# GRU over 32 steps followed by a top-4 mixture-of-experts layer

A Trainium2 kernel in raw Bass, and a series of changes to it. Each change is traced through the code, then its result is given.

The kernel runs 32 recurrent steps in eight chunks of four. For each step the tensor engine sums the bias, input and hidden products in one of two PSUM banks, `gates[t % 2]`, and the scalar and vector engines turn them into the next hidden state. Between steps, `filler` on the tensor engine and `slot` on the vector engine carry the expert layer for earlier chunks: router logits, top-4 selection, gated units, mixing, and the down projection with its residual. Gpsimd prepares the selector and identity constants and computes low-order parts of split operands, while the sync queue issues most loads and all stores. The engines have separate instruction streams, and counted semaphores such as `const_ready`, `bias_step`, `x_turned` and `mix_step` order them.

## The inputs

The reference program's inputs, by name, type and shape:

~~~text
x: float32 [32, 32, 256]
cond_2048: float32 [32, 256]
L0_cond_W_ih: float32 [256, 768]
L0_cond_W_hh: float32 [256, 768]
L0_cond_b_ih: float32 [768]
L0_cond_b_hh: float32 [768]
L0_ffn_w_router: float32 [256, 128]
L0_ffn_w_gate: float32 [256, 1024]
L0_ffn_w_up: float32 [256, 1024]
L0_ffn_w_down: float32 [128, 256]
L0_ffn_amplitudes: float32 [128, 8, 2]
L0_ffn_expert_scale: float32 [128]
L0_ffn_shared_w_gate: float32 [256, 256]
L0_ffn_shared_w_up: float32 [256, 256]
L0_ffn_shared_w_down: float32 [256, 256]
~~~

## The kernel

This version passes the check below. Parts that the changes do not touch are left out, as marked.

~~~python
from contextlib import ExitStack
import concourse.bass as bass
from concourse import mybir
F32 = mybir.dt.float32
F32R = mybir.dt.float32r
BF16 = mybir.dt.bfloat16
ALU = mybir.AluOpType
ACT = mybir.ActivationFunctionType
B, T, D = 32, 32, 256
P = 128
Q = 32
NJ = P // Q
FJ = D // NJ
KB = D // P
TC = P // B
NC = T // TC
E, K, I = 128, 8, 128
TOPK, EPS = 4, 1e-8
UW = 256
NU = K * I // UW + 1
RING = 2
NB = 3
LOWEST, HIGHEST = -3.0e38, 3.0e38
FIRST = 2
HN, R, Z, IN = 0, FJ, 2 * FJ, 3 * FJ
HALF = 3 * FJ
GI = 2 * HALF + FJ
WARM = 40
def build(nc, x, cond, w_ih, w_hh, b_ih, b_hh, w_router, w_gate, w_up, w_down, amplitudes, expert_scale,
          sw_gate, sw_up, sw_down, out):
    with ExitStack() as ctx:
        def sb(name, shape, dt=F32):
            return ctx.enter_context(nc.sbuf_tensor(name, shape, dt))
        def bank(name):
            return ctx.enter_context(nc.psum_tensor(name, [P, 512], F32))
        def sem(name):
            return ctx.enter_context(nc.semaphore(name))
        whh = sb("whh", [P, KB, 3 * D])
        wih = sb("wih", [P, KB, 3 * D])
        wraw = sb("wraw", [P, KB, 2, UW * NU])
        whi = sb("whi", [P, KB, 2, UW * NU], F32R)
# ... lines 42 to 46 left out
        dlo_w = sb("dlo_w", [P, 3, D], F32R)
        bi4 = sb("bi4", [NJ, 3, FJ])
        bh4 = sb("bh4", [NJ, 3, FJ])
        bsum = sb("bsum", [NJ, 3, 4 * FJ])
        bpart = sb("bpart", [NJ, 3, 4 * FJ], BF16)
        bias3 = sb("bias3", [P, 4 * FJ], BF16)
        empty = sb("empty", [P, 2 * P], BF16)
        pick4 = sb("pick4", [NJ, NJ, Q])
        pick = sb("pick", [P, NJ, Q], BF16)
        pick_tok = sb("pick_tok", [P, NJ, P], BF16)
        ident = sb("ident", [P, P])
        ident_r = sb("ident_r", [P, P], F32R)
        wih_hi = sb("wih_hi", [P, KB, 3 * D], F32R)
        wih_lo = sb("wih_lo", [P, KB, 3 * D], F32R)
        amp = sb("amp", [P, K, 2])
        amp2 = sb("amp2", [P, K, 2])
        pk = sb("pk", [P, K])
        psum_k = sb("psum_k", [P, 1])
        prec = sb("prec", [P, 1])
        scale_e = sb("scale_e", [P, 1])
        mix = sb("mix", [P, K])
        xj = sb("xj", [P, T, FJ])
        xT = sb("xT", [P, T, FJ])
        xtok = sb("xtok", [P, NC, D])
        h0 = sb("h0", [P, FJ])
        x_hi = sb("x_hi", [P, 2, KB, B, TC], F32R)
        x_lo = sb("x_lo", [P, 2, KB, B, TC], F32R)
# ... lines 74 to 83 left out
        pre = sb("pre", [P, FJ])
        sc_mul = sb("sc_mul", [P, FJ, 2])
        sc_add = sb("sc_add", [P, FJ, 2])
        sc_out = sb("sc_out", [P, FJ, 2])
# ... lines 88 to 90 left out
        shared = sb("shared", [P, 2, 2 * I])
        lx = sb("lx", [P, E + TOPK])
        v8 = sb("v8", [P, 8])
        keys = sb("keys", [P, 8])
        negmax = sb("negmax", [P, 1])
        ex = sb("ex", [P, E])
        exsum = sb("exsum", [P, 1])
        marked = sb("marked", [P, E + TOPK])
        em = sb("em", [P, E])
        sum4 = sb("sum4", [P, 1])
# ... lines 101 to 103 left out
        coef = sb("coef", [P, 2, K])
        qc = sb("qc", [P, K * I])
        half = sb("half", [P, 4 * I])
        quarter = sb("quarter", [P, 2 * I])
        mixed = sb("mixed", [P, I])
        dhi = sb("dhi", [P, 2, 3, P], F32R)
        dlo = sb("dlo", [P, 2, 3, P], F32R)
        ot = sb("ot", [P, 2, D])
        gates = [bank("gates0"), bank("gates1")]
        unit_bank = [bank(f"unit{n}") for n in range(NB)]
        route = bank("route")
        turned = bank("turned")
        down = bank("down")
        gi_bank = [turned, down]
        LOGITS, EMT, COEF = slice(0, 2 * E), slice(2 * E, 3 * E), slice(3 * E, 3 * E + K)
        last_turned, last_down = gates[1], gates[0]
        ld_bias = sem("ld_bias")
        ld_wih = [sem(f"ld_wih{s}") for s in range(KB)]
        ld_whh = [sem(f"ld_whh{s}") for s in range(KB)]
        ld_h0 = sem("ld_h0")
        ld_x0 = sem("ld_x0")
        ld_x1 = sem("ld_x1")
        ld_x2 = sem("ld_x2")
        ld_xtok = sem("ld_xtok")
        ld_mix = sem("ld_mix")
        ld_routed = sem("ld_routed")
        ld_shared = sem("ld_shared")
        ld_router = sem("ld_router")
        ld_down = sem("ld_down")
        zeroed = sem("zeroed")
        const_ready = sem("const_ready")
        ident_ready = sem("ident_ready")
        wih_split = sem("wih_split")
        xhi_ready = sem("xhi_ready")
        xlo_ready = sem("xlo_ready")
        gi_psum = sem("gi_psum")
        bias_tok_psum = sem("bias_tok_psum")
        bias_tok_ready = sem("bias_tok_ready")
        gi_biased = sem("gi_biased")
        gi_hi = sem("gi_hi")
        gi_lo = sem("gi_lo")
        gi_loaded = [sem(f"gi_loaded{n}") for n in range(RING)]
        omz_ready = sem("omz_ready")
        empty_ready = sem("empty_ready")
        lx_ready = sem("lx_ready")
        tail_mix = sem("tail_mix")
        bias_step = sem("bias_step")
# ... lines 151 to 184 left out
        TOPK_STEPS = 7
        SPLITS = NU + 2
        EARLY_UNITS = 2
        LAST = NC - 1
        block = ctx.enter_context(nc.Block())
        def rows(w, s):
            return w.rearrange("(j s c) n -> s j c n", j=NJ, s=KB)[s]
        def gi_slot(n, a):
            early = {(FIRST, 0): (0, 1), (FIRST, 1): (0, 2), (FIRST + 1, 0): (0, 3), (FIRST + 1, 1): (1, 3)}
            return early.get((n, a), (n - 2, a))
        def gi_index(n, a):
            return 2 * (n - FIRST) + a
        def gi_due(c, k):
            return [(n, a) for n in range(FIRST, NC) for a in range(2) if gi_slot(n, a) == (c, k)]
        def x_due(c, k):
            early = {FIRST: (0, 0), FIRST + 1: (0, 2)}
            return [n for n in range(FIRST, NC) if early.get(n, (n - 3, 3)) == (c, k)]
        def after(c, k):
            return (c, k - 1) if k else (c - 1, TC - 1)
        def unit_order(p):
            return list(range(NU)) if p < NC - 1 else [NU - 1] + list(range(NU - 1))
        def load_x(queue, t0, t1, loaded):
            for j in range(NJ):
                queue.dma_start(xj[Q * j:Q * (j + 1), t0:t1, :], x[:, t0:t1, FJ * j:FJ * (j + 1)]).then_inc(loaded, 16)
        @block.sync
        def _(sp):
            load_x(sp, 0, TC, ld_x0)
            for s in range(KB):
                sp.dma_start(wih[:, s, :], rows(w_ih, s)).then_inc(ld_wih[s], 16)
            for s in range(KB):
                sp.dma_start(whh[:, s, 0:D], rows(w_hh, s)[:, :, 2 * D:3 * D]).then_inc(ld_whh[s], 16)
                sp.dma_start(whh[:, s, D:3 * D], rows(w_hh, s)[:, :, 0:2 * D]).then_inc(ld_whh[s], 16)
            load_x(sp, TC, 4 * TC, ld_x1)
            for s in range(KB):
                sp.dma_start(rraw[:, s, :], rows(w_router, s)).then_inc(ld_router, 16)
            for g, up, loaded, c0, c1 in ((w_gate, w_up, ld_routed, 0, K * I),
                                          (sw_gate, sw_up, ld_shared, K * I, K * I + 2 * I)):
                for s in range(KB):
                    sp.dma_start(wraw[:, s, 0, c0:c1], rows(g, s)).then_inc(loaded, 16)
                    sp.dma_start(wraw[:, s, 1, c0:c1], rows(up, s)).then_inc(loaded, 16)
            load_x(sp, 4 * TC, T, ld_x2)
            sp.dma_start(amp[:, :, :], amplitudes).then_inc(ld_mix, 16)
            sp.dma_start(scale_e[:, :], expert_scale.rearrange("(e o) -> e o", o=1)).then_inc(ld_mix, 16)
            sp.dma_start(draw[:, 0, :], w_down).then_inc(ld_down, 16)
            sp.dma_start(draw[:, 1:3, :], sw_down.rearrange("(s p) n -> p s n", p=P)).then_inc(ld_down, 16)
            for t in range(TC):
                sp.dma_start(xtok[Q * t:Q * (t + 1), :, :],
                             x.rearrange("b (c t) d -> t b c d", t=TC)[t]).then_inc(ld_xtok, 16)
            def relayout(n):
                sp.wait_ge(gi_lo, gi_index(n, 1) + 1)
                if n == FIRST:
                    sp.wait_ge(bias_tok_ready, 6)
                if n >= FIRST + RING:
                    sp.wait_ge(pre_ready, TC * (n - RING + 1))
                for j in range(NJ):
                    sp.dma_start(gi[Q * j:Q * (j + 1), n % RING].bitcast(F32), gi_halves[:, n % 2, j].bitcast(F32))\
                        .then_inc(gi_loaded[n % RING], 16)
            def store(p):
                sp.wait_ge(out_ready, p + 1)
                sp.dma_start(out.rearrange("b (c t) d -> c t b d", t=TC)[p], ot[:, p % 2, :]).then_inc(stored[p % 2], 16)
            relayout(FIRST)
            relayout(FIRST + 1)
            for p in range(NC):
                if FIRST + 2 + p < NC:
                    relayout(FIRST + 2 + p)
                store(p)
            for parity in range(2):
                sp.wait_ge(stored[parity], 16 * (NC // 2))
        @block.gpsimd
        def _(pool):
            pool.dma_start(h0[:, :], cond.rearrange("b (j c) -> j b c", j=NJ)).then_inc(ld_h0, 16)
            pool.wait_ge(zeroed, 1)
            pool.affine_select(out=pick4[:, :, :], in_=pick4[:, :, :], compare_op=ALU.not_equal, fill=1.0,
                               base=0, pattern=[[-1, NJ], [0, Q]], channel_multiplier=1).then_inc(const_ready, 1)
            pool.wait_ge(zeroed, 4)
            for a in range(3):
                for which, width in ((pick, Q), (pick_tok, P)):
                    pool.affine_select(out=which[:, :, :], in_=which[:, :, :], compare_op=ALU.not_equal, fill=1.0,
                                       base=-Q * a, pattern=[[-1, NJ], [0, width]], channel_multiplier=1)\
                        .then_inc(const_ready, 1)
                pool.wait_ge(const_ready, 3 + 2 * a)
            pool.affine_select(out=ident[:, :], in_=ident[:, :], compare_op=ALU.not_equal, fill=1.0,
                               base=0, pattern=[[-1, P]], channel_multiplier=1).then_inc(const_ready, 1)
            def halves(t):
                c, k = t // TC, t % TC
                pool.wait_ge(hT_ready, t + 2)
                if k == 0 and c >= 2:
                    pool.wait_ge(unit_ready, NU * (c - 1))
                pool.tensor_copy(hThi[:, c % 2, :, k, :], hT[:, c % 2, :, k, :]).then_inc(hThi_ready, 1)
                pool.wait_ge(hThi_ready, t + 1)
                pool.tensor_tensor(hTlo[:, c % 2, :, k, :], hT[:, c % 2, :, k, :],
                                   hThi[:, c % 2, :, k, :].bitcast(F32), ALU.subtract).then_inc(hTlo_ready, 1)
            def mix_basis(p):
                pool.wait_ge(coef_ready, p + 1)
                pool.wait_ge(q_ready, NU * p + NU - 1)
                pool.tensor_tensor(qc[:, :].rearrange("p (k i) -> p k i", k=K),
                                   q[:, p % 2, :].rearrange("p (k i) -> p k i", k=K),
                                   coef[:, p % 2, :].rearrange("p (k o) -> p k o", o=1).to_broadcast([P, K, I]),
# ... lines 283 to 293 left out
            def lo_unit(u):
                pool.wait_ge(w_hi, u + 2)
                cols = slice(UW * u, UW * (u + 1))
                for s in range(KB):
                    pool.tensor_tensor(wlo[:, s, :, cols], wraw[:, s, :, cols], whi[:, s, :, cols].bitcast(F32),
                                       ALU.subtract).then_inc(w_lo_late, 1)
            def lo_down():
                pool.wait_ge(w_hi, SPLITS)
                pool.tensor_tensor(dlo_w[:, :, :], draw[:, :, :], dhi_w[:, :, :].bitcast(F32), ALU.subtract)\
                    .then_inc(w_lo_late, 1)
            def lo_x(n):
                pool.wait_ge(xhi_ready, n - FIRST + 1)
                pool.tensor_tensor(x_lo[:, n % 2].rearrange("p s b t -> p t s b"),
                                   xT[:, TC * n:TC * (n + 1), :].rearrange("p t (s b) -> p t s b", s=KB),
                                   x_hi[:, n % 2].bitcast(F32).rearrange("p s b t -> p t s b"),
                                   ALU.subtract).then_inc(xlo_ready, 1)
            def lo_gi(n, a):
                pool.wait_ge(gi_hi, gi_index(n, a) + 1)
                part = gi_halves[:, n % 2, 2 * a:2 * a + 2]
                pool.tensor_tensor(part[:, :, HALF + R:HALF + IN], part[:, :, HALF + R:HALF + IN].bitcast(F32),
                                   part[:, :, R:IN].bitcast(F32), ALU.subtract).then_inc(gi_lo, 1)
            def lo_bias():
                for n in range(2):
                    pool.wait_ge(bias_tok_ready, 4)
                    pool.tensor_tensor(gi_halves[:, n, :, HALF:HALF + FJ], bias_tok[:, :, HN:HN + FJ],
                                       gi_halves[:, n, :, HN:HN + FJ].bitcast(F32), ALU.subtract)\
                        .then_inc(bias_tok_ready, 1)
            pool.wait_ge(wih_split, 1)
            pool.tensor_tensor(wih_lo[:, 1, :], wih[:, 1, :], wih_hi[:, 1, :].bitcast(F32), ALU.subtract)\
                .then_inc(wih_split, 1)
            for c in range(NC):
# ... lines 325 to 335 left out
                            lo_unit(3)
                        if k == 1:
                            lo_unit(4)
                        if k == 3:
                            lo_down()
                    if k == 0 and c >= 2:
                        mix_basis(c - 2)
            mix_basis(LAST - 1)
            scaled = q[:, LAST % 2, :]
            pool.wait_ge(q_ready, NU * LAST + 3)
            pool.tensor_tensor(half[:, 0:2 * I], scaled[:, 0:2 * I], scaled[:, 2 * I:4 * I], ALU.add)\
                .then_inc(tail_mix, 1)
            pool.wait_ge(tail_mix, 1)
            pool.wait_ge(q_ready, NU * LAST + 4)
            pool.tensor_tensor(quarter[:, :], half[:, 0:2 * I], scaled[:, 4 * I:6 * I], ALU.add).then_inc(tail_mix, 1)
        @block.scalar
        def _(act):
            for name, dst in ((b_ih, bi4), (b_hh, bh4)):
                act.dma_start(dst[:, :, :], name.rearrange("(g j c) -> j g c", g=3, j=NJ)).then_inc(ld_bias, 16)
            act.wait_ge(const_ready, 8)
            act.activation(ident_r[:, :], ident[:, :], ACT.Copy).then_inc(ident_ready, 1)
            for s in range(KB):
                act.wait_ge(ld_wih[s], 16)
            act.activation(wih_hi[:, :, :], wih[:, :, :], ACT.Copy).then_inc(wih_split, 1)
            def hi_x(n):
                act.wait_ge(x_turned, n)
                if n >= FIRST + 2:
                    act.wait_ge(gi_psum, gi_index(n - 2, 1) + 1)
                act.activation(x_hi[:, n % 2].rearrange("p s b t -> p t s b"),
                               xT[:, TC * n:TC * (n + 1), :].rearrange("p t (s b) -> p t s b", s=KB),
                               ACT.Copy).then_inc(xhi_ready, 1)
            def hi_gi(n, a):
                act.wait_ge(gi_biased, gi_index(n, a) + 1)
                part = gi_halves[:, n % 2, 2 * a:2 * a + 2]
                act.activation(part[:, :, R:IN], part[:, :, HALF + R:HALF + IN].bitcast(F32), ACT.Copy)\
                    .then_inc(gi_hi, 1)
            def copy_bias_tok():
                act.wait_ge(bias_tok_psum, 1)
                for a in range(2):
                    act.activation(bias_tok[:, 2 * a:2 * a + 2, :], gi_bank[a][:, :].rearrange("p (j n) -> p j n", j=2),
                                   ACT.Copy).then_inc(bias_tok_ready, 1)
                act.wait_ge(bias_tok_ready, 2)
                for n in range(2):
                    act.activation(gi_halves[:, n, :, HN:HN + FJ], bias_tok[:, :, HN:HN + FJ], ACT.Copy)\
                        .then_inc(bias_tok_ready, 1)
            def tanh_rz(t):
                act.wait_ge(gates_ready, t + 1)
                act.activation(trz[:, :], gates[t % 2][:, R:R + 2 * FJ], ACT.Tanh, scale=0.5).then_inc(rz_ready, 1)
                act.wait_ge(rz_ready, t + 1)
                act.activation(sc_mul[:, :, 1], trz[:, FJ:2 * FJ], ACT.Copy, bias=0.5, scale=-0.5)\
                    .then_inc(omz_ready, 1)
            def tanh_n(t):
                act.wait_ge(pre_ready, t + 1)
                act.activation(sc_add[:, :, 0], pre[:, :], ACT.Tanh).then_inc(n_ready, 1)
            def hi_router():
                act.wait_ge(ld_router, 16 * KB)
                act.activation(wrouter[:, :, 0, :], rraw[:, :, :], ACT.Copy).then_inc(w_hi, 1)
            def hi_unit(u):
                act.wait_ge(ld_routed if u < NU - 1 else ld_shared, 16 * 2 * KB)
                cols = slice(UW * u, UW * (u + 1))
                act.activation(whi[:, :, :, cols], wraw[:, :, :, cols], ACT.Copy).then_inc(w_hi, 1)
            def hi_down():
                act.wait_ge(ld_down, 32)
                act.activation(dhi_w[:, :, :], draw[:, :, :], ACT.Copy).then_inc(w_hi, 1)
            def tanh_gate(n):
                act.wait_ge(unit_ready, n + 1)
                if n >= 2:
                    act.wait_ge(p1_ready, n - 1)
                act.activation(th[:, n % 2, :], unit_bank[n % NB][:, 0:UW], ACT.Tanh, scale=0.5)\
                    .then_inc(th_ready, 1)
            def softmax_exp(p):
                act.wait_ge(topk_step, TOPK_STEPS * p + 3)
                act.activation(ex[:, :], lx[:, 0:E], ACT.Exp, bias=negmax[:, :], accum_out=exsum[:, :])\
                    .then_inc(ex_ready, 1)
            def copy_emT(p):
                act.wait_ge(emT_turned, p + 1)
                act.activation(emT[:, :], route[:, EMT], ACT.Copy).then_inc(emT_ready, 1)
            def hi_turned(p, source, parts, step):
                act.wait_ge(turned_ready, step)
                if p >= 2:
                    act.wait_ge(down_ready, p - 1)
                act.activation(dhi[:, p % 2, parts, :], source[:, 0:3 * P].rearrange("p (a b) -> p a b", a=3)[:, parts],
                               ACT.Copy).then_inc(dhi_ready, 1)
# ... lines 419 to 467 left out
            tanh_gate(NU * LAST + 3)
            hi_turned(LAST - 1, turned, slice(0, 3), LAST + 1)
            tanh_gate(NU * LAST + 4)
            hi_turned(LAST, last_turned, slice(0, 1), LAST + 2)
        @block.tensor
        def _(pe):
            def x_part(t):
                g = gates[t % 2]
                if t == TC:
                    pe.wait_ge(x_turned, 2)
                for j in range(NJ):
                    which, bias = (pick4[:, j, :], bsum[:, 0, :]) if t == 0 else \
                        (pick[0:2 * Q + NJ, j, :], bias3[0:2 * Q + NJ, :])
                    pe.matmul(g[Q * j:Q * (j + 1), 0:4 * FJ], which, bias,
                              start=True, stop=False, skip_group_check=True)
                for s in range(KB):
                    if t == 0:
                        pe.wait_ge(ld_wih[s], 16)
                    for j in range(NJ):
                        pe.matmul(g[Q * j:Q * (j + 1), R:4 * FJ], xT[:, t, B * s:B * (s + 1)],
                                  wih[:, s, :].rearrange("p (g j c) -> p j g c", g=3, j=NJ)[:, j],
                                  start=False, stop=False, skip_group_check=True)
            def gi_part(n, a):
                dst = gi_bank[a]
                i = gi_index(n, a)
                if i >= 2:
                    pe.wait_ge(gi_biased, i - 1)
                if i == 0:
                    pe.wait_ge(wih_split, 3)
                    pe.wait_ge(bias_tok_ready, 2)
                if a == 0:
                    pe.wait_ge(xlo_ready, n - FIRST + 1)
                c = gi_slot(n, a)[0]
                if c >= 3:
                    pe.wait_ge(out_ready if a else dlo_ready, c - 2)
                for s in range(KB):
                    for m, (st, w) in enumerate(((x_hi, wih_hi), (x_hi, wih_lo), (x_lo, wih_hi))):
                        last = pe.matmul(dst[:, :].rearrange("p (j n) -> p j n", j=2)[:, :, R:4 * FJ],
                                         st[:, n % 2, s, :, :].rearrange("p b t -> p (b t)"),
                                         w[:, s, :].rearrange("p (g j c) -> p j g c", g=3, j=NJ)[:, 2 * a:2 * a + 2],
                                         start=(s == 0 and m == 0), stop=(s == KB - 1 and m == 2))
                last.then_inc(gi_psum, 1)
            def bias_for_tokens():
                pe.wait_ge(bias_step, 11)
                for j in range(NJ):
                    last = pe.matmul(gi_bank[j // 2][:, 4 * FJ * (j % 2):4 * FJ * (j % 2 + 1)],
                                     pick_tok[0:2 * Q + NJ, j, :], bias3[0:2 * Q + NJ, :], start=True, stop=True)
                last.then_inc(bias_tok_psum, 1)
            def inject(t):
                n = t // TC
                if t % TC == 0:
                    pe.wait_ge(gi_loaded[n % RING], 16 * NJ * ((n - FIRST) // RING + 1))
                for a in range(2):
                    pe.matmul(gates[t % 2][:, 0:HALF], ident_r[:, :], gi[:, n % RING, t % TC, HALF * a:HALF * (a + 1)],
                              start=(a == 0), stop=False, skip_group_check=True)
            def h_part(t):
                pe.wait_ge(hT_ready, t + 1)
                g = gates[t % 2]
                for s in range(KB):
                    if t == 0:
                        pe.wait_ge(ld_whh[s], 32)
                    for j in range(NJ):
                        st = hT0[:, B * s:B * (s + 1)] if t == 0 else hT[:, (t - 1) // TC % 2, s, (t - 1) % TC, :]
                        last = pe.matmul(g[Q * j:Q * (j + 1), HN:HN + 3 * FJ], st,
                                         whh[:, s, :].rearrange("p (g j c) -> p j g c", g=3, j=NJ)[:, j],
                                         start=False, stop=(s == KB - 1), skip_group_check=True)
                last.then_inc(gates_ready, 1)
            def three(dst, p, cols, blocks):
                for s in blocks:
                    for n, (st, w) in enumerate(((hThi, whi), (hThi, wlo), (hTlo, whi))):
                        last = pe.matmul(dst, st[:, p % 2, s, :, :].rearrange("p t b -> p (t b)"), w[:, s, :, cols],
                                         start=(s == 0 and n == 0), stop=(s == KB - 1 and n == 2))
                return last
            def logits(p):
                pe.wait_ge(hTlo_ready, TC * (p + 1))
                if p == 0:
                    pe.wait_ge(w_lo, 1)
                else:
# ... lines 546 to 567 left out
            def turn_em(p):
                pe.wait_ge(topk_step, TOPK_STEPS * p + 5)
                pe.transpose(route[:, EMT], em[:, :], ident[:, :]).then_inc(emT_turned, 1)
            def coefficients(p):
                if p == 0:
                    pe.wait_ge(mix_step, 6)
                pe.wait_ge(emT_ready, p + 1)
                pe.matmul(route[:, COEF], emT[:, :], mix[:, :], start=True, stop=True).then_inc(coef_psum, 1)
            def turn_hidden(p):
# ... lines 577 to 581 left out
                if p >= 1:
                    pe.wait_ge(dlo_ready, p)
                pe.transpose(turned[:, 0:P], mixed[:, :], ident[:, :])
                pe.transpose(turned[:, P:2 * P], shared[:, p % 2, 0:P], ident[:, :])
                pe.transpose(turned[:, 2 * P:3 * P], shared[:, p % 2, P:2 * P], ident[:, :]).then_inc(turned_ready, 1)
            def project(p):
                n = p + 4
# ... lines 589 to 600 left out
            def last_shared_turned():
                pe.wait_ge(q_ready, NU * LAST + 1)
                for a in range(1, 3):
                    last = pe.transpose(last_turned[:, P * a:P * (a + 1)], shared[:, LAST % 2, P * (a - 1):P * a],
                                        ident[:, :])
                last.then_inc(turned_ready, 1)
            def last_shared_projected():
                pe.wait_ge(dlo_ready, LAST)
                for a in range(1, 3):
                    for n, (st, w) in enumerate(((dhi, dhi_w), (dhi, dlo_w), (dlo, dhi_w))):
                        pe.matmul(last_down[:, 0:D], st[:, LAST % 2, a, :], w[:, a, :],
                                  start=(a == 1 and n == 0), stop=False, skip_group_check=True)
            def last_mixed():
                pe.wait_ge(tail_mix, 2)
                for n, part in enumerate((quarter[:, 0:I], quarter[:, I:2 * I], q[:, LAST % 2, 6 * I:7 * I],
                                          q[:, LAST % 2, 7 * I:8 * I])):
                    if n == 2:
                        pe.wait_ge(q_ready, NU * NC)
                    last = pe.matmul(last_turned[:, 0:P], part, ident[:, :], start=(n == 0), stop=(n == 3))
                last.then_inc(turned_ready, 1)
                pe.wait_ge(dhi_ready, LAST + 2)
# ... lines 622 to 637 left out
                        turn_em(p)
                        unit(NU * p + 2, [1])
                        if p >= 1:
                            turn_hidden(p - 1)
                        unit(NU * p + 3, range(KB))
                        coefficients(p)
                    if k == 3:
                        if p >= 1:
                            project(p - 1)
                        unit(NU * p + 4, range(KB))
                if (c, k) == (0, 0):
                    bias_for_tokens()
                for n, a in gi_due(c, k):
                    gi_part(n, a)
            pe.wait_ge(empty_ready, 1)
            for _ in range(WARM):
                pe.matmul(route[:, 0:2 * P], empty[:, 0:P], empty[:, :], start=True, stop=True)
            pe.wait_ge(const_ready, 1)
            pe.wait_ge(bias_step, 3)
            pe.wait_ge(x_turned, 1)
            x_part(0)
            pe.wait_ge(ident_ready, 1)
            pe.wait_ge(bias_step, 11)
            for c in range(NC):
                for k in range(TC):
                    t = TC * c + k
                    h_part(t)
                    if t + 1 < TC * FIRST:
                        x_part(t + 1)
                    elif t + 1 < T:
                        inject(t + 1)
                    filler(c, k)
            n = NU * LAST
            logits(LAST)
            unit(n, range(KB))
            unit(n + 1, [0])
            turn_em(LAST)
            unit(n + 1, [1])
            unit(n + 2, [0])
            coefficients(LAST)
            last_shared_turned()
            unit(n + 2, [1])
            unit(n + 3, range(KB))
            last_shared_projected()
            turn_hidden(LAST - 1)
            unit(n + 4, range(KB))
            project(LAST - 1)
            last_mixed()
        @block.vector
        def _(dve):
            dve.memset(empty[:, :], 0.0).then_inc(empty_ready, 1)
            for zeros in (pick4, pick, pick_tok):
                dve.memset(zeros[:, :, :], 0.0).then_inc(zeroed, 1)
            dve.memset(ident[:, :], 0.0).then_inc(zeroed, 1)
            dve.memset(bias3[:, :], 0.0).then_inc(zeroed, 1)
            dve.memset(sc_mul[:, :, :], 0.0).then_inc(zeroed, 1)
            dve.memset(lx[:, E:E + TOPK], LOWEST).then_inc(zeroed, 1)
            dve.memset(keys[:, TOPK:8], LOWEST).then_inc(zeroed, 1)
            dve.wait_ge(ld_bias, 32)
            dve.tensor_copy(bsum[:, 0, HN:HN + FJ], bh4[:, 2, :]).then_inc(bias_step, 1)
            dve.tensor_tensor(bsum[:, 0, R:R + 2 * FJ].rearrange("j (g c) -> j g c", g=2), bi4[:, 0:2, :], bh4[:, 0:2, :],
                              ALU.add).then_inc(bias_step, 1)
            dve.tensor_copy(bsum[:, 0, IN:IN + FJ], bi4[:, 2, :]).then_inc(bias_step, 1)
            dve.wait_ge(bias_step, 3)
            dve.wait_ge(zeroed, 8)
            dve.wait_ge(ld_x0, 16 * NJ)
            dve.transpose(xT[:, 0:TC, :].rearrange("p t f -> p (t f)"),
                          xj[:, 0:TC, :].rearrange("p t f -> p (t f)")).then_inc(x_turned, 1)
            dve.wait_ge(ld_h0, 16)
            dve.transpose(hT0[:, :], h0[:, :]).then_inc(hT_ready, 1)
            dve.tensor_scalar(hhalf[:, :], h0[:, :], 0.5, None, ALU.mult).then_inc(hhalf_ready, 1)
            for a in range(3):
                dve.tensor_copy(bpart[:, a, :], bsum[:, a, :]).then_inc(bias_step, 1)
                dve.wait_ge(bias_step, 4 + 3 * a)
                dve.tensor_copy(bias3[Q * a:Q * a + NJ, :], bpart[:, a, :]).then_inc(bias_step, 1)
                if a < 2:
                    dve.tensor_tensor(bsum[:, a + 1, :], bsum[:, a, :], bpart[:, a, :], ALU.subtract)\
                        .then_inc(bias_step, 1)
                    dve.wait_ge(bias_step, 6 + 3 * a)
            dve.wait_ge(wih_split, 1)
            dve.tensor_tensor(wih_lo[:, 0, :], wih[:, 0, :], wih_hi[:, 0, :].bitcast(F32), ALU.subtract)\
                .then_inc(wih_split, 1)
            def gru_step(t):
# ... lines 721 to 734 left out
                dve.tensor_tensor_scan(sc_out[:, :, :].rearrange("p f a -> p (f a)"),
                                       sc_mul[:, :, :].rearrange("p f a -> p (f a)"),
                                       sc_add[:, :, :].rearrange("p f a -> p (f a)"),
                                       0.0, ALU.mult, ALU.add).then_inc(h_ready, 1)
# ... lines 739 to 743 left out
            def turn_x(t0, t1, loaded):
                dve.wait_ge(loaded, 16 * NJ)
                dve.transpose(xT[:, t0:t1, :].rearrange("p t f -> p (t f)"),
                              xj[:, t0:t1, :].rearrange("p t f -> p (t f)")).then_inc(x_turned, 1)
            def lo_router():
                dve.wait_ge(w_hi, 1)
                dve.tensor_tensor(wrouter[:, :, 1, :], rraw[:, :, :],
                                  wrouter[:, :, 0, :].bitcast(F32), ALU.subtract).then_inc(w_lo, 1)
            def lo_unit(u):
                dve.wait_ge(w_hi, u + 2)
                cols = slice(UW * u, UW * (u + 1))
                dve.tensor_tensor(wlo[:, :, :, cols], wraw[:, :, :, cols], whi[:, :, :, cols].bitcast(F32),
                                  ALU.subtract).then_inc(w_lo, 1)
            def mixing_table():
                dve.wait_ge(ld_mix, 32)
                dve.tensor_tensor(amp2[:, :, :], amp[:, :, :], amp[:, :, :], ALU.mult).then_inc(mix_step, 1)
                dve.wait_ge(mix_step, 1)
                dve.tensor_tensor(pk[:, :], amp2[:, :, 0], amp2[:, :, 1], ALU.add).then_inc(mix_step, 1)
                dve.wait_ge(mix_step, 2)
                dve.tensor_reduce(psum_k[:, :], pk[:, :], mybir.AxisListType.X, ALU.add).then_inc(mix_step, 1)
                dve.wait_ge(mix_step, 3)
                dve.tensor_scalar(prec[:, :], psum_k[:, :], EPS, None, ALU.add).then_inc(mix_step, 1)
                dve.wait_ge(mix_step, 4)
                dve.reciprocal(prec[:, :], prec[:, :]).then_inc(mix_step, 1)
                dve.wait_ge(mix_step, 5)
                dve.tensor_scalar(mix[:, :], pk[:, :], prec[:, :], scale_e[:, :], ALU.mult, ALU.mult)\
                    .then_inc(mix_step, 1)
            def gated_p1(n):
                dve.wait_ge(th_ready, n + 1)
                if n >= 2:
                    dve.wait_ge(q_ready, n - 1)
                dve.scalar_tensor_tensor(out=p1[:, n % 2, :], in0=th[:, n % 2, :], scalar=1.0,
                                         in1=unit_bank[n % NB][:, 0:UW], op0=ALU.add, op1=ALU.mult)\
                    .then_inc(p1_ready, 1)
            def gated_q(n):
                p = n // NU
                u = unit_order(p)[n % NU]
                dve.wait_ge(p1_ready, n + 1)
                if n % NU == 0 and p >= 2:
                    dve.wait_ge(pool_mix, 4 * (p - 2) + 1)
                dst = q[:, p % 2, UW * u:UW * (u + 1)] if u < NU - 1 else shared[:, p % 2, :]
                dve.scalar_tensor_tensor(out=dst, in0=p1[:, n % 2, :], scalar=0.5, in1=unit_bank[n % NB][:, UW:2 * UW],
                                         op0=ALU.mult, op1=ALU.mult).then_inc(q_ready, 1)
            def scaled_q(u):
# ... lines 788 to 799 left out
            def bias_gi(n, a):
                i = gi_index(n, a)
                dve.wait_ge(gi_psum, i + 1)
                if n >= FIRST + 2 and a == 0:
                    dve.wait_ge(gi_loaded[n % RING], 16 * NJ * ((n - FIRST) // RING))
                dve.tensor_tensor(gi_halves[:, n % 2, 2 * a:2 * a + 2, HALF + R:GI].bitcast(F32),
                                  gi_bank[a][:, :].rearrange("p (j n) -> p j n", j=2)[:, :, R:4 * FJ],
                                  bias_tok[:, 2 * a:2 * a + 2, R:4 * FJ], ALU.add).then_inc(gi_biased, 1)
            def copy_logits(p):
                dve.wait_ge(logits_ready, p + 1)
                dve.tensor_reduce(lx[:, 0:E], route[:, LOGITS].rearrange("p (a e) -> p e a", a=2), mybir.AxisListType.X,
                                  ALU.add).then_inc(lx_ready, 1)
            def topk_max(p):
                dve.wait_ge(lx_ready, p + 1)
                dve.max(v8[:, :], lx[:, 0:E]).then_inc(topk_step, 1)
            def topk_keys(p):
                dve.wait_ge(topk_step, TOPK_STEPS * p + 1)
                dve.tensor_scalar(negmax[:, :], v8[:, 0:1], -1.0, None, ALU.mult).then_inc(topk_step, 1)
                dve.tensor_copy(keys[:, 0:TOPK], v8[:, 0:TOPK]).then_inc(topk_step, 1)
            def topk_mark(p):
                dve.wait_ge(topk_step, TOPK_STEPS * p + 3)
                dve.match_replace(out=marked[:, :], in_to_replace=keys[:, :], in_values=lx[:, :],
                                  imm_value=HIGHEST).then_inc(topk_step, 1)
            def topk_em(p):
                dve.wait_ge(topk_step, TOPK_STEPS * p + 4)
                dve.wait_ge(ex_ready, p + 1)
                dve.scalar_tensor_tensor(out=em[:, :], in0=marked[:, 0:E], scalar=HIGHEST, in1=ex[:, :],
                                         op0=ALU.is_equal, op1=ALU.mult, accum_out=sum4[:, :]).then_inc(topk_step, 1)
            def topk_den(p):
                dve.wait_ge(topk_step, TOPK_STEPS * p + 5)
                dve.scalar_tensor_tensor(out=den[:, :], in0=exsum[:, :], scalar=EPS, in1=sum4[:, :],
                                         op0=ALU.mult, op1=ALU.add).then_inc(topk_step, 1)
            def topk_rec(p):
                dve.wait_ge(topk_step, TOPK_STEPS * p + 6)
                dve.reciprocal(rec[:, :], den[:, :]).then_inc(topk_step, 1)
            def scale_coefficients(p):
                dve.wait_ge(topk_step, TOPK_STEPS * (p + 1))
                dve.wait_ge(coef_psum, p + 1)
                dve.tensor_scalar(coef[:, p % 2, :], route[:, COEF], rec[:, :], 0.5 if p == LAST else 1.0,
                                  ALU.mult, ALU.mult).then_inc(coef_ready, 1)
            def lo_turned(p, source, parts, step):
                dve.wait_ge(dhi_ready, step)
                dve.tensor_tensor(dlo[:, p % 2, parts, :], source[:, 0:3 * P].rearrange("p (a b) -> p a b", a=3)[:, parts],
                                  dhi[:, p % 2, parts, :].bitcast(F32), ALU.subtract).then_inc(dlo_ready, 1)
            def residual(p, source):
                dve.wait_ge(down_ready, p + 1)
                if p == 0:
                    dve.wait_ge(ld_xtok, 16 * TC)
                if p >= 2:
                    dve.wait_ge(stored[p % 2], 16 * (p // 2))
                dve.tensor_tensor(ot[:, p % 2, :], source[:, 0:D], xtok[:, p, :], ALU.add).then_inc(out_ready, 1)
            def slot(c, k):
                p = c - 1
                for n, a in gi_due(*after(c, k)):
                    bias_gi(n, a)
                if c == 0:
                    if k == 0:
                        turn_x(TC, 3 * TC, ld_x1)
                    if k == 1:
                        turn_x(3 * TC, 4 * TC, ld_x1)
                        lo_router()
                    if k == 2:
                        lo_unit(0)
                    if k == 3:
                        lo_unit(1)
                elif k == 0:
                    copy_logits(p)
                    topk_max(p)
                    if p >= 1:
                        gated_p1(NU * p - 1)
                    topk_keys(p)
                    if p >= 1:
                        gated_q(NU * p - 1)
                    topk_mark(p)
                elif k == 1:
                    topk_em(p)
                    if p == 0:
                        mixing_table()
                    gated_p1(NU * p)
                    topk_den(p)
                    gated_q(NU * p)
                    topk_rec(p)
                elif k == 2:
                    gated_p1(NU * p + 1)
                    if p >= 1:
                        lo_turned(p - 1, turned, slice(0, 3), p)
                    gated_q(NU * p + 1)
                    scale_coefficients(p)
                elif k == 3:
                    gated_p1(NU * p + 2)
                    gated_p1(NU * p + 3)
                    gated_q(NU * p + 2)
                    gated_q(NU * p + 3)
                    if p >= 1:
                        residual(p - 1, down)
# ... lines 895 to 924 left out
_INS = ['x', 'cond_2048', 'L0_cond_W_ih', 'L0_cond_W_hh', 'L0_cond_b_ih', 'L0_cond_b_hh', 'L0_ffn_w_router',
        'L0_ffn_w_gate', 'L0_ffn_w_up', 'L0_ffn_w_down', 'L0_ffn_amplitudes', 'L0_ffn_expert_scale',
        'L0_ffn_shared_w_gate', 'L0_ffn_shared_w_up', 'L0_ffn_shared_w_down']
_OUT = ((B, T, D), 'float32')
def kernel(**inputs):
# ... lines 930 to 935 left out
    for name in _INS:
        a = _np.ascontiguousarray(inputs[name])
        arrays[f"in_{name}_dram"] = a
        args.append(nc.dram_tensor(f"in_{name}_dram", a.shape, _mybir.dt.from_np(a.dtype), kind="ExternalInput").ap())
    shape, dtype = _OUT
    out = nc.dram_tensor("out_0_dram", shape, _mybir.dt.from_np(_np.dtype(dtype)), kind="ExternalOutput").ap()
# ... lines 942 to 945 left out
~~~

## The check

Each version is built for the chip and then run in the instruction-level simulator with its race detector on. The run must end, and the outputs must be finite and agree with the reference within bounds. A version can fail by a data race (a PSUM bank conflict among them), a semaphore race, a deadlock, NaN or inf, wrong values, a read of memory that it has not written, or a refusal by the build. The simulator fills memory that was never written with NaN and refuses most reads of bytes that still belong to an earlier tile.

## Change 1, to the kernel above

~~~diff
--- before.py
+++ after.py
@@ -130,7 +130,6 @@
         ld_shared = sem("ld_shared")
         ld_router = sem("ld_router")
         ld_down = sem("ld_down")
-        zeroed = sem("zeroed")
         const_ready = sem("const_ready")
         ident_ready = sem("ident_ready")
         wih_split = sem("wih_split")
@@ -208,7 +207,6 @@
                 queue.dma_start(xj[Q * j:Q * (j + 1), t0:t1, :], x[:, t0:t1, FJ * j:FJ * (j + 1)]).then_inc(loaded, 16)
         @block.sync
         def _(sp):
-            load_x(sp, 0, TC, ld_x0)
             for s in range(KB):
                 sp.dma_start(wih[:, s, :], rows(w_ih, s)).then_inc(ld_wih[s], 16)
             for s in range(KB):
@@ -223,8 +221,6 @@
                     sp.dma_start(wraw[:, s, 0, c0:c1], rows(g, s)).then_inc(loaded, 16)
                     sp.dma_start(wraw[:, s, 1, c0:c1], rows(up, s)).then_inc(loaded, 16)
             load_x(sp, 4 * TC, T, ld_x2)
-            sp.dma_start(amp[:, :, :], amplitudes).then_inc(ld_mix, 16)
-            sp.dma_start(scale_e[:, :], expert_scale.rearrange("(e o) -> e o", o=1)).then_inc(ld_mix, 16)
             sp.dma_start(draw[:, 0, :], w_down).then_inc(ld_down, 16)
             sp.dma_start(draw[:, 1:3, :], sw_down.rearrange("(s p) n -> p s n", p=P)).then_inc(ld_down, 16)
             for t in range(TC):
@@ -252,17 +248,24 @@
                 sp.wait_ge(stored[parity], 16 * (NC // 2))
         @block.gpsimd
         def _(pool):
-            pool.dma_start(h0[:, :], cond.rearrange("b (j c) -> j b c", j=NJ)).then_inc(ld_h0, 16)
-            pool.wait_ge(zeroed, 1)
+            pool.memset(pick4[:, :, :], 0.0).then_inc(const_ready, 1)
+            pool.wait_ge(const_ready, 1)
             pool.affine_select(out=pick4[:, :, :], in_=pick4[:, :, :], compare_op=ALU.not_equal, fill=1.0,
                                base=0, pattern=[[-1, NJ], [0, Q]], channel_multiplier=1).then_inc(const_ready, 1)
-            pool.wait_ge(zeroed, 4)
+            pool.memset(pick[:, :, :], 0.0).then_inc(const_ready, 1)
+            pool.memset(bias3[:, :], 0.0).then_inc(const_ready, 1)
+            pool.memset(ident[:, :], 0.0).then_inc(const_ready, 1)
+            pool.memset(sc_mul[:, :, :], 0.0).then_inc(const_ready, 1)
+            pool.memset(lx[:, E:E + TOPK], LOWEST).then_inc(const_ready, 1)
+            pool.memset(keys[:, TOPK:8], LOWEST).then_inc(const_ready, 1)
+            pool.memset(pick_tok[:, :, :], 0.0).then_inc(const_ready, 1)
+            pool.wait_ge(const_ready, 9)
             for a in range(3):
                 for which, width in ((pick, Q), (pick_tok, P)):
                     pool.affine_select(out=which[:, :, :], in_=which[:, :, :], compare_op=ALU.not_equal, fill=1.0,
                                        base=-Q * a, pattern=[[-1, NJ], [0, width]], channel_multiplier=1)\
                         .then_inc(const_ready, 1)
-                pool.wait_ge(const_ready, 3 + 2 * a)
+                pool.wait_ge(const_ready, 11 + 2 * a)
             pool.affine_select(out=ident[:, :], in_=ident[:, :], compare_op=ALU.not_equal, fill=1.0,
                                base=0, pattern=[[-1, P]], channel_multiplier=1).then_inc(const_ready, 1)
             def halves(t):
@@ -352,7 +355,9 @@
         def _(act):
             for name, dst in ((b_ih, bi4), (b_hh, bh4)):
                 act.dma_start(dst[:, :, :], name.rearrange("(g j c) -> j g c", g=3, j=NJ)).then_inc(ld_bias, 16)
-            act.wait_ge(const_ready, 8)
+            load_x(act, 0, TC, ld_x0)
+            act.dma_start(h0[:, :], cond.rearrange("b (j c) -> j b c", j=NJ)).then_inc(ld_h0, 16)
+            act.wait_ge(const_ready, 16)
             act.activation(ident_r[:, :], ident[:, :], ACT.Copy).then_inc(ident_ready, 1)
             for s in range(KB):
                 act.wait_ge(ld_wih[s], 16)
@@ -364,6 +369,8 @@
                 act.activation(x_hi[:, n % 2].rearrange("p s b t -> p t s b"),
                                xT[:, TC * n:TC * (n + 1), :].rearrange("p t (s b) -> p t s b", s=KB),
                                ACT.Copy).then_inc(xhi_ready, 1)
+            act.dma_start(amp[:, :, :], amplitudes).then_inc(ld_mix, 16)
+            act.dma_start(scale_e[:, :], expert_scale.rearrange("(e o) -> e o", o=1)).then_inc(ld_mix, 16)
             def hi_gi(n, a):
                 act.wait_ge(gi_biased, gi_index(n, a) + 1)
                 part = gi_halves[:, n % 2, 2 * a:2 * a + 2]
@@ -652,7 +659,7 @@
             pe.wait_ge(empty_ready, 1)
             for _ in range(WARM):
                 pe.matmul(route[:, 0:2 * P], empty[:, 0:P], empty[:, :], start=True, stop=True)
-            pe.wait_ge(const_ready, 1)
+            pe.wait_ge(const_ready, 2)
             pe.wait_ge(bias_step, 3)
             pe.wait_ge(x_turned, 1)
             x_part(0)
@@ -686,20 +693,13 @@
         @block.vector
         def _(dve):
             dve.memset(empty[:, :], 0.0).then_inc(empty_ready, 1)
-            for zeros in (pick4, pick, pick_tok):
-                dve.memset(zeros[:, :, :], 0.0).then_inc(zeroed, 1)
-            dve.memset(ident[:, :], 0.0).then_inc(zeroed, 1)
-            dve.memset(bias3[:, :], 0.0).then_inc(zeroed, 1)
-            dve.memset(sc_mul[:, :, :], 0.0).then_inc(zeroed, 1)
-            dve.memset(lx[:, E:E + TOPK], LOWEST).then_inc(zeroed, 1)
-            dve.memset(keys[:, TOPK:8], LOWEST).then_inc(zeroed, 1)
             dve.wait_ge(ld_bias, 32)
             dve.tensor_copy(bsum[:, 0, HN:HN + FJ], bh4[:, 2, :]).then_inc(bias_step, 1)
             dve.tensor_tensor(bsum[:, 0, R:R + 2 * FJ].rearrange("j (g c) -> j g c", g=2), bi4[:, 0:2, :], bh4[:, 0:2, :],
                               ALU.add).then_inc(bias_step, 1)
             dve.tensor_copy(bsum[:, 0, IN:IN + FJ], bi4[:, 2, :]).then_inc(bias_step, 1)
             dve.wait_ge(bias_step, 3)
-            dve.wait_ge(zeroed, 8)
+            dve.wait_ge(const_ready, 9)
             dve.wait_ge(ld_x0, 16 * NJ)
             dve.transpose(xT[:, 0:TC, :].rearrange("p t f -> p (t f)"),
                           xj[:, 0:TC, :].rearrange("p t f -> p (t f)")).then_inc(x_turned, 1)
@@ -858,6 +858,7 @@
                     if k == 1:
                         turn_x(3 * TC, 4 * TC, ld_x1)
                         lo_router()
+                        mixing_table()
                     if k == 2:
                         lo_unit(0)
                     if k == 3:
@@ -873,8 +874,6 @@
                     topk_mark(p)
                 elif k == 1:
                     topk_em(p)
-                    if p == 0:
-                        mixing_table()
                     gated_p1(NU * p)
                     topk_den(p)
                     gated_q(NU * p)
~~~

The change moves the constant memsets from vector to gpsimd, replaces `zeroed` with `const_ready`, issues several loads from the scalar queue, and calls `mixing_table` earlier. Two things are to be checked: whether the `const_ready` thresholds 2, 9 and 16 each cover the writes their waiters depend on, and whether the `ld_mix` loads are issued without depending on vector work that follows `mixing_table`.

Gpsimd adds one to `const_ready` per instruction: the `pick4` memset makes 1, its select 2, and seven memsets ending with `pick_tok` make 9. There gpsimd itself waits. Six selects then make 15, and the `ident` select makes 16. Vector's wait for 9 stands before its first writes to `bias3`, and nine counts exist only once all nine instructions are done. The tensor engine waits for 2 and then for `x_turned`, which vector raises after its wait for 9, so the ones in `pick4` are in place. Scalar's 16 covers every write, and `ident_ready`, raised behind it, carries `pick`, `pick_tok` and `ident` to the tensor engine.

The two `ld_mix` loads stand between `def hi_x(n):` and `def hi_gi(n, a):`, at block level, so each is issued once. Ahead of them scalar waits for `const_ready` at 16 and for both `ld_wih` semaphores. Gpsimd's sixteen instructions wait only on `const_ready`, and the `wih` loads wait for nothing. `ld_mix` thus reaches 2 × 16 = 32, the full count, without vector work behind `mixing_table`.

Verdict: it passes the check.

Result: the version passed the check.

## Change 2, on top of change 1

~~~diff
--- before.py
+++ after.py
@@ -118,8 +118,8 @@
         LOGITS, EMT, COEF = slice(0, 2 * E), slice(2 * E, 3 * E), slice(3 * E, 3 * E + K)
         last_turned, last_down = gates[1], gates[0]
         ld_bias = sem("ld_bias")
-        ld_wih = [sem(f"ld_wih{s}") for s in range(KB)]
-        ld_whh = [sem(f"ld_whh{s}") for s in range(KB)]
+        ld_wih = sem("ld_wih")
+        ld_whh = sem("ld_whh")
         ld_h0 = sem("ld_h0")
         ld_x0 = sem("ld_x0")
         ld_x1 = sem("ld_x1")
@@ -208,10 +208,10 @@
         @block.sync
         def _(sp):
             for s in range(KB):
-                sp.dma_start(wih[:, s, :], rows(w_ih, s)).then_inc(ld_wih[s], 16)
+                sp.dma_start(wih[:, s, :], rows(w_ih, s)).then_inc(ld_wih, 16)
             for s in range(KB):
-                sp.dma_start(whh[:, s, 0:D], rows(w_hh, s)[:, :, 2 * D:3 * D]).then_inc(ld_whh[s], 16)
-                sp.dma_start(whh[:, s, D:3 * D], rows(w_hh, s)[:, :, 0:2 * D]).then_inc(ld_whh[s], 16)
+                sp.dma_start(whh[:, s, 0:D], rows(w_hh, s)[:, :, 2 * D:3 * D]).then_inc(ld_whh, 16)
+                sp.dma_start(whh[:, s, D:3 * D], rows(w_hh, s)[:, :, 0:2 * D]).then_inc(ld_whh, 16)
             load_x(sp, TC, 4 * TC, ld_x1)
             for s in range(KB):
                 sp.dma_start(rraw[:, s, :], rows(w_router, s)).then_inc(ld_router, 16)
@@ -359,8 +359,7 @@
             act.dma_start(h0[:, :], cond.rearrange("b (j c) -> j b c", j=NJ)).then_inc(ld_h0, 16)
             act.wait_ge(const_ready, 16)
             act.activation(ident_r[:, :], ident[:, :], ACT.Copy).then_inc(ident_ready, 1)
-            for s in range(KB):
-                act.wait_ge(ld_wih[s], 16)
+            act.wait_ge(ld_wih, 16 * KB)
             act.activation(wih_hi[:, :, :], wih[:, :, :], ACT.Copy).then_inc(wih_split, 1)
             def hi_x(n):
                 act.wait_ge(x_turned, n)
@@ -489,7 +488,7 @@
                               start=True, stop=False, skip_group_check=True)
                 for s in range(KB):
                     if t == 0:
-                        pe.wait_ge(ld_wih[s], 16)
+                        pe.wait_ge(ld_wih, 16 * (s + 1))
                     for j in range(NJ):
                         pe.matmul(g[Q * j:Q * (j + 1), R:4 * FJ], xT[:, t, B * s:B * (s + 1)],
                                   wih[:, s, :].rearrange("p (g j c) -> p j g c", g=3, j=NJ)[:, j],
@@ -532,7 +531,7 @@
                 g = gates[t % 2]
                 for s in range(KB):
                     if t == 0:
-                        pe.wait_ge(ld_whh[s], 32)
+                        pe.wait_ge(ld_whh, 16 * 2 * (s + 1))
                     for j in range(NJ):
                         st = hT0[:, B * s:B * (s + 1)] if t == 0 else hT[:, (t - 1) // TC % 2, s, (t - 1) % TC, :]
                         last = pe.matmul(g[Q * j:Q * (j + 1), HN:HN + 3 * FJ], st,
~~~

The change replaces the per-block semaphores in `ld_wih` and `ld_whh` with one semaphore each and waits for cumulative counts. Two things are to be checked: whether `ld_wih` at `16 * (s + 1)` in `x_part` means that `wih[:, s, :]` has landed, and whether `ld_whh` at `16 * 2 * (s + 1)` in `h_part` means that both pieces of `whh[:, s, :]` have landed.

The sync queue issues two loads, of `wih[:, 0, :]` and `wih[:, 1, :]`, with no wait between them, and each adds 16 to the single `ld_wih`. In `x_part(0)` the tensor engine waits for `16 * (s + 1)`, which is 16 at block 0, and then reads `wih[:, 0, :]`. The Trainium skill's page "DMA: Bandwidth & Descriptors" says that a DMA's count of 16 is made up by engines finishing independently, and that completion is not FIFO per issuing engine.

A value of 16 can therefore come from the second load, or from parts of both. The wait can pass while `wih[:, 0, :]` has not landed. The waits for 32, at block 1 and in `act.wait_ge(ld_wih, 16 * KB)`, need the full total and are sound.

For `ld_whh`, four loads add 64 in all. The wait at block 0 is for 32, which any two of the four can supply, so this is a second fault of the same kind. `h_part(0)` is issued behind `x_part(0)`, so the ambiguous wait on `ld_wih` is met first: a semaphore race, and a hazard on a chip too.

Verdict: it fails with a semaphore race.

Result: the version failed with a semaphore race.

~~~text
SemaphoreRace: PE (I-928) waits for semaphore $101 ld_wih >= 16, which can be met by SP (I-52) (incremented it to 16) and also by SP (I-53) (incremented it to 32): on hardware the wait may pass after either.
~~~

## Change 3, on top of change 1

~~~diff
--- before.py
+++ after.py
@@ -207,6 +207,7 @@
                 queue.dma_start(xj[Q * j:Q * (j + 1), t0:t1, :], x[:, t0:t1, FJ * j:FJ * (j + 1)]).then_inc(loaded, 16)
         @block.sync
         def _(sp):
+            load_x(sp, 0, TC, ld_x0)
             for s in range(KB):
                 sp.dma_start(wih[:, s, :], rows(w_ih, s)).then_inc(ld_wih[s], 16)
             for s in range(KB):
@@ -248,11 +249,16 @@
                 sp.wait_ge(stored[parity], 16 * (NC // 2))
         @block.gpsimd
         def _(pool):
+            for name, dst in ((b_ih, bi4), (b_hh, bh4)):
+                pool.dma_start(dst[:, :, :], name.rearrange("(g j c) -> j g c", g=3, j=NJ)).then_inc(ld_bias, 16)
+            pool.dma_start(h0[:, :], cond.rearrange("b (j c) -> j b c", j=NJ)).then_inc(ld_h0, 16)
             pool.memset(pick4[:, :, :], 0.0).then_inc(const_ready, 1)
             pool.wait_ge(const_ready, 1)
             pool.affine_select(out=pick4[:, :, :], in_=pick4[:, :, :], compare_op=ALU.not_equal, fill=1.0,
                                base=0, pattern=[[-1, NJ], [0, Q]], channel_multiplier=1).then_inc(const_ready, 1)
             pool.memset(pick[:, :, :], 0.0).then_inc(const_ready, 1)
+            pool.dma_start(amp[:, :, :], amplitudes).then_inc(ld_mix, 16)
+            pool.dma_start(scale_e[:, :], expert_scale.rearrange("(e o) -> e o", o=1)).then_inc(ld_mix, 16)
             pool.memset(bias3[:, :], 0.0).then_inc(const_ready, 1)
             pool.memset(ident[:, :], 0.0).then_inc(const_ready, 1)
             pool.memset(sc_mul[:, :, :], 0.0).then_inc(const_ready, 1)
@@ -353,10 +359,6 @@
             pool.tensor_tensor(quarter[:, :], half[:, 0:2 * I], scaled[:, 4 * I:6 * I], ALU.add).then_inc(tail_mix, 1)
         @block.scalar
         def _(act):
-            for name, dst in ((b_ih, bi4), (b_hh, bh4)):
-                act.dma_start(dst[:, :, :], name.rearrange("(g j c) -> j g c", g=3, j=NJ)).then_inc(ld_bias, 16)
-            load_x(act, 0, TC, ld_x0)
-            act.dma_start(h0[:, :], cond.rearrange("b (j c) -> j b c", j=NJ)).then_inc(ld_h0, 16)
             act.wait_ge(const_ready, 16)
             act.activation(ident_r[:, :], ident[:, :], ACT.Copy).then_inc(ident_ready, 1)
             for s in range(KB):
@@ -369,8 +371,6 @@
                 act.activation(x_hi[:, n % 2].rearrange("p s b t -> p t s b"),
                                xT[:, TC * n:TC * (n + 1), :].rearrange("p t (s b) -> p t s b", s=KB),
                                ACT.Copy).then_inc(xhi_ready, 1)
-            act.dma_start(amp[:, :, :], amplitudes).then_inc(ld_mix, 16)
-            act.dma_start(scale_e[:, :], expert_scale.rearrange("(e o) -> e o", o=1)).then_inc(ld_mix, 16)
             def hi_gi(n, a):
                 act.wait_ge(gi_biased, gi_index(n, a) + 1)
                 part = gi_halves[:, n % 2, 2 * a:2 * a + 2]
~~~

The change moves the first `load_x` to the sync queue and the loads of `bi4`, `bh4`, `h0`, `amp` and `scale_e` to the gpsimd queue. Two things are to be checked: whether `ld_bias`, `ld_x0`, `ld_h0` and `ld_mix` each receive exactly the counts their waiters expect, and whether the `const_ready` thresholds still match the gpsimd writes now that loads stand among them.

The sync queue now issues `load_x(sp, 0, TC, ld_x0)`: four loads of 16, matching vector's wait for `16 * NJ`, which is 64. Gpsimd loads `bi4` and `bh4` for `ld_bias` at 32, `h0` for `ld_h0` at 16, and `amp` with `scale_e` for `ld_mix` at 32. The diff deletes the scalar loads of these same buffers, so each is written by one load per region. Every wait asks for the full sum on its semaphore, so the order of completion among the loads does not matter. The `ld_mix` loads stand behind only one gpsimd wait, for `const_ready` at 1, which the `pick4` memset ahead of it supplies.

The moved loads raise only their own `ld_` semaphores. The `const_ready` sequence keeps its counts: memset 1, select 2, seven memsets to 9, six selects to 15, and the `ident` select to 16. Gpsimd's waits at 1, 9, 11, 13 and 15 still separate each write from the select that rewrites the same constant. Vector's 9, scalar's 16 and the tensor engine's 2 cover the same writes as in the version it starts from.

Verdict: it passes the check.

Result: the version passed the check.

## Change 4, on top of change 3

~~~diff
--- before.py
+++ after.py
@@ -659,7 +659,7 @@
             pe.wait_ge(empty_ready, 1)
             for _ in range(WARM):
                 pe.matmul(route[:, 0:2 * P], empty[:, 0:P], empty[:, :], start=True, stop=True)
-            pe.wait_ge(const_ready, 2)
+            pe.wait_ge(const_ready, 1)
             pe.wait_ge(bias_step, 3)
             pe.wait_ge(x_turned, 1)
             x_part(0)
~~~

The change lowers the tensor engine's wait on `const_ready` before `x_part(0)` from 2 to 1. Two things are to be checked: whether the `affine_select` into `pick4` is ordered before the matmuls of `x_part(0)` that read it, and whether the `x_turned` count awaited there is raised only after vector's wait for `const_ready` at 9.

Gpsimd's memset of `pick4` raises `const_ready` to 1, and the `affine_select` that writes the ones raises it to 2. With the threshold at 1, this wait can pass while `pick4` holds only zeros, so this line alone no longer covers the select. Two more waits stand before `x_part(0)`: `pe.wait_ge(bias_step, 3)`, which covers `bsum`, and `pe.wait_ge(x_turned, 1)`.

On vector's queue, `dve.wait_ge(const_ready, 9)` comes before `dve.wait_ge(ld_x0, 16 * NJ)` and the transpose that raises `x_turned` to 1. The other printed transpose counted on `x_turned` is in `turn_x`, which is defined, and so called, later on the same queue. The nine counts are the `pick4` memset, its select and seven more memsets. Gpsimd stops at its own `pool.wait_ge(const_ready, 9)` before it issues any further select, so no later instruction can stand in for one of the nine.

The chain is therefore select done, `const_ready` at 9, transpose, `x_turned` at 1, matmul. The matmuls of `x_part(0)` read a finished `pick4`.

Verdict: it passes the check.

Result: the version passed the check.

## Change 5, on top of change 3

~~~diff
--- before.py
+++ after.py
@@ -858,7 +858,6 @@
                     if k == 1:
                         turn_x(3 * TC, 4 * TC, ld_x1)
                         lo_router()
-                        mixing_table()
                     if k == 2:
                         lo_unit(0)
                     if k == 3:
@@ -874,6 +873,8 @@
                     topk_mark(p)
                 elif k == 1:
                     topk_em(p)
+                    if p == 0:
+                        mixing_table()
                     gated_p1(NU * p)
                     topk_den(p)
                     gated_q(NU * p)
~~~

The change moves the call of `mixing_table` in `slot` from `c == 0`, `k == 1` to just after `topk_em` when `p == 0`. Two things are to be checked: whether `mix` is complete, with `mix_step` at 6, before `coefficients(0)` reads it, and whether no vector wait ahead of the new call depends on tensor work queued behind the wait on `mix_step`.

`mixing_table` makes six writes, each raising `mix_step` by one, and each after the first waits for the count before it. The sixth writes `mix`. `coefficients(0)` runs `pe.wait_ge(mix_step, 6)` before its matmul reads `mix`, and only all six steps together give 6. Moving the call leaves that order intact. The inputs are covered by `dve.wait_ge(ld_mix, 32)`, the full count of two gpsimd loads that stand behind only a wait for `const_ready` at 1.

In `filler`, `turn_em(p)` stands ahead of `coefficients(p)` in the same branch. For chunk 0 it waits for `topk_step` at 5, the count that `topk_em(0)` raises after the four steps of `topk_max`, `topk_keys` and `topk_mark`. Before the tensor engine can reach its wait on `mix_step`, vector has thus passed every wait up to and including those of `topk_em(0)`. The new call comes directly behind `topk_em`, and its own waits are on `ld_mix` and its own `mix_step` counts. None needs tensor work queued behind `coefficients(0)`, so `mix_step` reaches 6 and no circle closes.

Verdict: it passes the check.

Result: the version passed the check.

## Change 6, to the kernel above

~~~diff
--- before.py
+++ after.py
@@ -364,6 +364,8 @@
                 act.activation(x_hi[:, n % 2].rearrange("p s b t -> p t s b"),
                                xT[:, TC * n:TC * (n + 1), :].rearrange("p t (s b) -> p t s b", s=KB),
                                ACT.Copy).then_inc(xhi_ready, 1)
+            act.dma_start(amp[:, :, :], amplitudes).then_inc(ld_mix, 16)
+            act.dma_start(scale_e[:, :], expert_scale.rearrange("(e o) -> e o", o=1)).then_inc(ld_mix, 16)
             def hi_gi(n, a):
                 act.wait_ge(gi_biased, gi_index(n, a) + 1)
                 part = gi_halves[:, n % 2, 2 * a:2 * a + 2]
@@ -652,7 +654,7 @@
             pe.wait_ge(empty_ready, 1)
             for _ in range(WARM):
                 pe.matmul(route[:, 0:2 * P], empty[:, 0:P], empty[:, :], start=True, stop=True)
-            pe.wait_ge(const_ready, 1)
+            pe.wait_ge(const_ready, 2)
             pe.wait_ge(bias_step, 3)
             pe.wait_ge(x_turned, 1)
             x_part(0)
~~~

The change adds scalar-queue loads of `amp` and `scale_e` beside the existing sync-queue loads, and raises the tensor engine's `const_ready` wait before `x_part(0)` to 2. Two things are to be checked: whether `ld_mix` at 32 means that no write to `amp` or `scale_e` is outstanding when `mixing_table` reads them, and whether `const_ready` reaches 2 without needing work behind that wait.

The sync queue still loads `amp` and `scale_e`, each adding 16 to `ld_mix`, and none of the loads ahead of them on that queue has a wait. The scalar queue now issues the same two loads into the same buffers, after waiting only for `const_ready` at 8 and for the `ld_wih` semaphores. Neither engine waits on `ld_mix` before its loads. The Trainium skill's page "DMA: Bandwidth & Descriptors" gives a completion semaphore as the only ordering between DMAs, so the two writes of `amp` are unordered.

The total on `ld_mix` is now 64, while `mixing_table` waits for 32. Both loads of `amp` can supply 32 before either load of `scale_e` has landed, and a write can still be outstanding when vector reads. This place breaks.

As for `const_ready`, the `pick4` select makes 1, and the first `pick` select, behind `pool.wait_ge(zeroed, 4)`, makes 2. Vector's opening memsets supply those four counts with no wait ahead, so that threshold is reached without the tensor engine. What remains is the pair of unordered writes to `amp`, a data race.

Verdict: it fails with a data race.

Result: the version failed with a data race.

~~~text
RaceCondition: Single-core race (core 0)
WRITE(amp) without proper synchronization with prior op WRITE(amp) that updates ld_mix to 16, but this WRITE only waited on ld_mix >= 0. Both are SDMA packets (numbered per (queue, engine) ring, over the whole run, in the order their producers registered them): prior is packets on HWDGE queue of Activation (qActDynamicHW) engines 0,1,2,3,4,5,6,7,8,9,10,11,12,13,14,15 (#2 on engine 0); current is packets on HWDGE queue of SP (qSPDynamicHW) engines 0,1,2,3,4,5,6,7,8,9,10,11,12,13,14,15 (#28 on engine 0): different DMA queues, and nothing but a waited semaphore orders packets across queues. Remed [cut]
[cut]
~~~
